# Splitting the evacuation of the attention value products between ScalarE and VectorE

A Trainium2 kernel in raw Bass, reviewed for correctness before it was run.

## The reference

~~~python
import numpy as np
import jax
import jax.numpy as jnp
def _softmax(x, axis=-1):
    return jax.nn.softmax(x, axis=axis)
def _gelu(x):
    return jax.nn.gelu(x, approximate=True)
def _silu(x):
    return jax.nn.silu(x)
def _sigmoid(x):
    return jax.nn.sigmoid(x)
def _layernorm(x, axis=-1, eps=1e-05):
    m = jnp.mean(x, axis=axis, keepdims=True)
    v = jnp.var(x, axis=axis, keepdims=True)
    return (x - m) / jnp.sqrt(v + eps)
def _scatter_add(tgt, idx, src, axis=0):
    return tgt.at[idx].add(src)
def _segment_sum(src, seg, n):
    return jax.ops.segment_sum(src, seg, n)
kernel_name = 'mk_macaron_d1_jaxref_r8_3621d6'
def setup_inputs(seed: int=0):
    np.random.seed(seed)
    _w = jnp.asarray
    def _L0_attn_setup():
        import jax, jax.numpy as jnp
        import numpy as np
        B, N, DE, H, DH = (2, 128, 128, 16, 64)
        DK = H * DH
        MIN_EXP = -30.0
        EPS = 0.0001
        key = jax.random.key(seed)
        ks = jax.random.split(key, 8)
        def g(i, shape, sc=1.0):
            return jax.random.normal(ks[i], shape, jnp.float32) * sc
        freqs = 10000.0 ** (-np.arange(DH // 2, dtype=np.float64) / (DH // 2))
        omega = jnp.asarray(np.tile(freqs[None, :], (H, 1)), jnp.float32)
        return {'x': g(0, (B, N, DE)), 'Wq': g(1, (DE, 2 * DK), 1.0 / np.sqrt(DE)), 'Wk': g(2, (DE, 2 * DK), 1.0 / np.sqrt(DE)), 'Wv': g(3, (DE, 2 * DK), 1.0 / np.sqrt(DE)), 'Wo': g(4, (2 * DK, DE), 1.0 / np.sqrt(2 * DK)), 'omega': omega, 'mu_raw': g(5, (H,)) - 2.0, 'sigma_raw': g(6, (H,)), 'eta_raw': jnp.ones((H,), jnp.float32), 'gamma_raw': jnp.ones((H,), jnp.float32), 'tau': jnp.ones((H,), jnp.float32), 'nu_raw': jnp.ones((H,), jnp.float32) * 4.0}
    _L0_attn_in = _L0_attn_setup()
    def _L0_ffn_setup():
        import jax, jax.numpy as jnp
        import numpy as np
        B, S, D = (4, 256, 128)
        E, K = (8, 2)
        H = 176
        key = jax.random.key(seed)
        kx, kr, k1, k2, k3 = jax.random.split(key, 5)
        s = 0.02
        return {'x': jax.random.normal(kx, (B, S, D), dtype=jnp.float32), 'w_router': jax.random.normal(kr, (E, D), dtype=jnp.float32) * s, 'w1': jax.random.normal(k1, (E, D, H), dtype=jnp.float32) * s, 'w2': jax.random.normal(k2, (E, H, D), dtype=jnp.float32) * s, 'w3': jax.random.normal(k3, (E, D, H), dtype=jnp.float32) * s}
    _L0_ffn_in = _L0_ffn_setup()
    _d = {'L0_attn_x': _L0_attn_in['x'], 'L0_attn_Wq': _L0_attn_in['Wq'], 'L0_attn_Wk': _L0_attn_in['Wk'], 'L0_attn_Wv': _L0_attn_in['Wv'], 'L0_attn_Wo': _L0_attn_in['Wo'], 'L0_attn_omega': _L0_attn_in['omega'], 'L0_attn_mu_raw': _L0_attn_in['mu_raw'], 'L0_attn_sigma_raw': _L0_attn_in['sigma_raw'], 'L0_attn_eta_raw': _L0_attn_in['eta_raw'], 'L0_attn_gamma_raw': _L0_attn_in['gamma_raw'], 'L0_attn_tau': _L0_attn_in['tau'], 'L0_attn_nu_raw': _L0_attn_in['nu_raw'], 'L0_ffn_w_router': _L0_ffn_in['w_router'], 'L0_ffn_w1': _L0_ffn_in['w1'], 'L0_ffn_w2': _L0_ffn_in['w2'], 'L0_ffn_w3': _L0_ffn_in['w3']}
    _x0 = _d['L0_attn_x']
    _d['L0_attn_x'] = jax.random.normal(jax.random.fold_in(jax.random.key(seed), 1), (8, 512, 128), dtype=_x0.dtype)
    del _x0
    return _d
def reference(L0_attn_x, L0_attn_Wq, L0_attn_Wk, L0_attn_Wv, L0_attn_Wo, L0_attn_omega, L0_attn_mu_raw, L0_attn_sigma_raw, L0_attn_eta_raw, L0_attn_gamma_raw, L0_attn_tau, L0_attn_nu_raw, L0_ffn_w_router, L0_ffn_w1, L0_ffn_w2, L0_ffn_w3):
    def _L0_attn_ref(x, Wq, Wk, Wv, Wo, omega, mu_raw, sigma_raw, eta_raw, gamma_raw, tau, nu_raw):
        import jax, jax.numpy as jnp
        import numpy as np
        B, N, DE, H, DH = (2, 128, 128, 16, 64)
        DK = H * DH
        MIN_EXP = -30.0
        EPS = 0.0001
        B_, N_, _ = x.shape
        H_, d_half = omega.shape
        DH_ = 2 * d_half
        DKt = H_ * DH_
        def cproj(W):
            z = x @ W
            D = W.shape[1] // 2
            zc = jax.lax.complex(z[..., :D], z[..., D:])
            return zc.reshape(B_, N_, H_, DH_)
        q, k, v = (cproj(Wq), cproj(Wk), cproj(Wv))
        om = jnp.concatenate([omega, -omega], axis=-1)
        t = jnp.arange(N_, dtype=jnp.float32)
        ang = t[:, None, None] * om[None]
        phase = jax.lax.complex(jnp.cos(ang), jnp.sin(ang))
        qr = q * phase[None]
        kr = k * phase[None]
        mu = jax.nn.sigmoid(mu_raw) + EPS
        dt = jnp.abs(t[:, None] - t[None, :])
        E = jnp.exp(jnp.clip(-mu[:, None, None] * dt[None], MIN_EXP, 0.0))
        s = jnp.einsum('bihd,bjhd->bhij', qr, jnp.conj(kr)).real
        qn = (q.real ** 2 + q.imag ** 2).sum(-1).transpose(0, 2, 1)
        kn = (k.real ** 2 + k.imag ** 2).sum(-1).transpose(0, 2, 1)
        sigma_sq = jax.nn.softplus(sigma_raw)
        eta_sq = jax.nn.softplus(eta_raw)
        gamma_sq = jax.nn.softplus(gamma_raw)
        V = (sigma_sq / (2.0 * mu))[:, None, None] * (1.0 - E * E) + (eta_sq + gamma_sq)[:, None, None]
        maha = jnp.maximum(qn[..., None] + (E * E)[None] * kn[:, :, None, :] - 2.0 * E[None] * s, 0.0) / V[None]
        nu = jax.nn.softplus(nu_raw)
        coef = (-0.5 * tau * (nu + DH_))[None, :, None, None]
        logits = coef * jnp.log1p(maha / nu[None, :, None, None]) - 0.5 * DH_ * jnp.log(V)[None]
        causal = t[:, None] >= t[None, :]
        logits = jnp.where(causal[None, None], logits, -jnp.inf)
        A = jax.nn.softmax(logits, axis=-1)
        out = jnp.einsum('bhij,bjhd->bihd', A.astype(v.dtype), v)
        y = jnp.concatenate([out.real.reshape(B_, N_, DKt), out.imag.reshape(B_, N_, DKt)], axis=-1)
        return y @ Wo
    def _L0_ffn_ref(x, w_router, w1, w2, w3):
        import jax, jax.numpy as jnp
        import numpy as np
        B, S, D = (4, 256, 128)
        E, K = (8, 2)
        H = 176
        bsz, seqlen, dim = x.shape
        xf = x.reshape(-1, dim)
        scores = jax.nn.softmax(xf @ w_router.T, axis=-1)
        expert_weights, expert_indices = jax.lax.top_k(scores, K)
        h = jax.nn.silu(jnp.einsum('td,edh->eth', xf, w1)) * jnp.einsum('td,edh->eth', xf, w3)
        y = jnp.einsum('eth,ehd->etd', h, w2)
        y_t = jnp.swapaxes(y, 0, 1)
        sel = jnp.take_along_axis(y_t, expert_indices[:, :, None], axis=1)
        out = jnp.sum(expert_weights[:, :, None] * sel, axis=1)
        return out.reshape(bsz, seqlen, dim)
    x = L0_attn_x
    x = x + 0.5 * _L0_ffn_ref(_layernorm(x, axis=-1), L0_ffn_w_router, L0_ffn_w1, L0_ffn_w2, L0_ffn_w3)
    x = x + _L0_attn_ref(_layernorm(x, axis=-1), L0_attn_Wq, L0_attn_Wk, L0_attn_Wv, L0_attn_Wo, L0_attn_omega, L0_attn_mu_raw, L0_attn_sigma_raw, L0_attn_eta_raw, L0_attn_gamma_raw, L0_attn_tau, L0_attn_nu_raw)
    x = x + 0.5 * _L0_ffn_ref(_layernorm(x, axis=-1), L0_ffn_w_router, L0_ffn_w1, L0_ffn_w2, L0_ffn_w3)
    return x
_drawn_inputs = setup_inputs
def setup_inputs(seed=0):
    import zlib
    import numpy as np
    out = dict(_drawn_inputs(seed))
    spreads = {'L0_attn_eta_raw': (1.0, 0.6),
     'L0_attn_gamma_raw': (1.0, 0.6),
     'L0_attn_tau': (1.0, 0.2),
     'L0_attn_nu_raw': (4.0, 0.6)}
    factors = {'L0_ffn_w_router': 8.0, 'L0_ffn_w1': 8.0, 'L0_ffn_w2': 8.0, 'L0_ffn_w3': 8.0}
    for name, (base, spread) in spreads.items():
        noise = np.random.default_rng([zlib.crc32(name.encode()), seed]).standard_normal(out[name].shape)
        drawn = base * np.exp(spread * noise) if base else spread * noise
        out[name] = jnp.asarray(drawn.astype(out[name].dtype))
    for name, factor in factors.items():
        out[name] = (out[name] * factor).astype(out[name].dtype)
    return out
~~~

## The kernel before

This version passed the check below.

Parts that the change does not touch are left out, as marked.

~~~python
from contextlib import ExitStack
import numpy as np
import concourse.bass as bass
from concourse import mybir
F32 = mybir.dt.float32
F32R = mybir.dt.float32r
ALU = mybir.AluOpType
ACT = mybir.ActivationFunctionType
AX = mybir.AxisListType
P = 128
D = 128
B, N = 8, 512
TILES = N // P
TT = B * TILES
H, DH = 16, 64
NE, FH = 8, 176
HC = NE * FH // P
LN_EPS = 1e-5
MU_EPS = 1e-4
MIN_EXP = -30.0
MASKED = -1e18
COEF_MIN = 1e-20
HIGHEST = 3.0e38
OFF = {0: 0, 2: 128, 3: 512, 1: 1024}
ORDER = (0, 2, 3, 1)
SW = 1280
(NEG_MU, NEG_A, A_PLUS_B, LAM_SCALE, NEG_LN_NU, INV_COEF, COEF, NEG_NU_A, NEG_COEF, U_MIN) = range(10)
NPAR = 10
TWO_PI_HI, TWO_PI_MID = 6.28125, 0.0019350051879882812
TWO_PI_LO = float(2 * np.pi - TWO_PI_HI - TWO_PI_MID)
ROUND_MAGIC = 12582912.0
PI_BELOW = 3.1415925
# ... lines 33 to 59 left out
def dense_phase(nc, s, layer):
    first, last_phase = layer == 0, layer == 1
    tag = f"_d{layer}"
    with ExitStack() as ctx:
        sb = lambda name, shape, dt=F32: ctx.enter_context(nc.sbuf_tensor(name + tag, shape, dt))
        sem = lambda name: s.D1[name] if last_phase and name in s.D1 else ctx.enter_context(nc.semaphore(name + tag))
# ... lines 66 to 71 left out
        GT = 3 * TILES
# ... lines 73 to 125 left out
        SLOTS = B * HC
        COPY, TURN, ADD, STATS, AGGR = range(1, 6)
        GROUPS = ((0, 2), (2, 5), (5, 8))
        TURN_AT = {2: 6, 3: 8, 4: 10, 5: 38, 6: 40, 7: 42}
        LOGIT_AT = {2: 12, 3: 12, 4: 13, 5: 45, 6: 45, 7: 46}
        ROUTE_AT = (None, 13, 46)
        EXP_AT = (None, 14, 47)
        EXPAND_AT = {b: (b - 1) * HC + 8 for b in range(2, B)}
        SPREAD_AT = {b: (b - 1) * HC + 9 for b in range(1, B)}
        REFINED = {1: 2, 2: 3, 5: 4, 7: 5}
        AGAIN_AT = {0: 51, 1: 53, 2: 62, 3: 76, 4: 82, 5: 84} if first else {}
        VALUE_AT = (24, 34, 56, 67) if first else ()
        PIECES = ((0, 2), (2, 5), (5, HC))
# ... lines 139 to 214 left out
        def _(pe):
            def turn_x(j, bank):
                pe.wait_ge(xn_act, j + 1 if first else j - 1)
                if j < 2:
                    pe.wait_ge(xn_dve, j + 1)
                else:
                    pe.wait_ge(xlo_done, j)
                for q in range(TILES):
# ... lines 223 to 237 left out
            def spread(b):
                if b == 0:
                    pe.wait_ge(wexp_first, 1)
                else:
                    pe.wait_ge(wexp_act, b)
                    wait(pe, hid_done, (b - 1) * HC)
# ... lines 244 to 341 left out
            if first:
                turn_y(B - 1)
            for half in range(0 if first else 2):
                pe.wait_ge(y_out, B + half)
                for k in (2 * half, 2 * half + 1):
# ... lines 347 to 360 left out
        def _(a):
# ... lines 362 to 366 left out
            def copy_out(c):
                a.wait_ge(y_slot, (c + 1) * HC)
                wait(a, y_turned, c)
                a.activation(yT[:], y_bank[c % 2], ACT.Copy, scale=0.5).then_inc(y_out, 1)
            def root(n, b0, b1):
                nc.scalar.preload_act_table_set("natural_log_exp_and_others")
# ... lines 373 to 387 left out
            def high(j, bank):
                b = j % B
                a.wait_ge(xt_done, j + 1)
                a.activation(s.xT[0][:, b * N:(b + 1) * N], bank, ACT.Copy).then_inc(xhi_done, 1)
            def exponentials(g):
                n = (GROUPS[g][1] - GROUPS[g][0]) * TILES
                a.wait_ge(gap_done, g + 1)
                a.activation(e_s[:, 0:n], gap[:, 0:n], ACT.Exp).then_inc(exp_done, 1)
            def expand(b):
                a.wait_ge(w_done, group_of(b) + 1)
                wait(a, wb_done, b - 1)
                a.activation(wexp[:, b % 2], w[:, tiles(b, b + 1)].unsqueeze(3).broadcast_to([P, TILES, NE, P // NE]),
                             ACT.Copy).then_inc(wexp_act, 1)
            def weights_high(n):
                cols = slice(PIECES[n][0] * P, PIECES[n][1] * P)
                a.activation(s.w13[0][:].rearrange("p (a c) -> p a c", a=2)[:, :, cols], w13_raw[:, :, cols],
                             ACT.Copy).then_inc(w13_hi, 1)
            def down_high(n):
                cols = slice(PIECES2[n][0] * P, PIECES2[n][1] * P)
                a.activation(s.w2s[0][:, cols], w2_raw[:, cols], ACT.Copy).then_inc(w2_hi, 1)
            def angles(g):
                a.wait_ge(angle_in, 32)
# ... lines 410 to 419 left out
            if first:
# ... lines 421 to 428 left out
                a.wait_ge(wr_in, 32)
                a.activation(s.wr[:, 0:NE], wr_raw[:], ACT.Copy).then_inc(wr_hi, 1)
                root(0, 0, 2)
                a.wait_ge(rstd_done, 1)
# ... lines 433 to 445 left out
                a.activation(wexp[:, 0], w[:, tiles(0, 1)].unsqueeze(3).broadcast_to([P, TILES, NE, P // NE]),
                             ACT.Copy).then_inc(wexp_first, 1)
            expand(1)
            for e in range(SLOTS):
# ... lines 450 to 453 left out
                wait(a, y_slot, e - 1)
                a.activation(hid_hi[:, par], hid[:, par], ACT.Copy).then_inc(hi_done, 1)
                if c > 0 and k == COPY:
                    copy_out(c - 1)
# ... lines 458 to 474 left out
                for j0, table in ((0, TURN_AT), (B, AGAIN_AT)):
                    b = at(table, e + 2)
                    if b is not None:
                        a.wait_ge(rstd_done, (2 if b < 5 else 3) if j0 == 0 else 4 + b // 3)
                        normalise(j0 + b, 0, TILES // 2)
                    b = at(table, e + 1)
                    if b is not None:
                        normalise(j0 + b, TILES // 2, TILES)
                if first and e == 83:
                    a.wait_ge(s.S["w_in"], 16)
                    a.activation(s.wqk0[0], s.wqk_raw, ACT.Copy).then_inc(s.S["w_hi"], 1)
                for g in range(4 if first else 0):
                    if e == (0, 1, 3, 12)[g]:
                        angles(g)
# ... lines 489 to 496 left out
                if e - 1 in VALUE_AT:
                    a.wait_ge(wv_t, VALUE_AT.index(e - 1) + 1)
                    wait(a, wp_mm, VALUE_AT.index(e - 1))
                    a.activation(wvT[:], value_bank(VALUE_AT.index(e - 1)), ACT.Copy).then_inc(wv_sb, 1)
                if e - 2 in VALUE_AT:
                    g = VALUE_AT.index(e - 2)
                    a.wait_ge(wp_mm, g + 1)
                    a.activation(s.wp[0][:, g * N:(g + 1) * N], value_bank(g), ACT.Copy).then_inc(wp_hi, 1)
            if first:
                nc.scalar.preload_act_table_set("natural_log_exp_and_others")
# ... lines 507 to 516 left out
                a.activation(s.knorm, s.p6[:], ACT.Identity,
                             bias=s.hp0[:, NEG_NU_A:NEG_NU_A + 1]).then_inc(s.S["norm_done"], 1)
            for half in range(0 if first else 2):
                cols = slice(half * N // 2, (half + 1) * N // 2)
                a.wait_ge(y_slot, SLOTS)
                a.wait_ge(y_turned, B - 1)
                a.activation(yT[:, cols], y_bank[(B - 1) % 2][:, cols], ACT.Copy, scale=0.5).then_inc(y_out, 1)
        @block.gpsimd
        def _(g):
# ... lines 526 to 553 left out
        def _(v):
# ... lines 555 to 666 left out
            def wrap(g, part):
# ... lines 668 to 673 left out
                elif part < 5:
                    size_ = (TWO_PI_HI, TWO_PI_MID, TWO_PI_LO)[part - 2]
                    op = stt(angle[:, g], cos_t[:, g], -size_, angle[:, g], ALU.mult, ALU.add)
                else:
                    op = ts(angle[:, g], angle[:, g], PI_BELOW, -PI_BELOW, ALU.min, ALU.max)
                op.then_inc(wrap_done, 1)
# ... lines 680 to 868 left out
            if first:
# ... lines 870 to 876 left out
                tt(two(s.by_sin), two(s.pQK[:]), both(s.sin0), ALU.mult).then_inc(s.S["bs_done"], 1)
            for half in range(0 if first else 2):
                v.wait_ge(y_turned, B + half)
                xc = s.x_sb[:, TT - TILES + 2 * half:TT - TILES + 2 * half + 2, :]
                tt(xc, w_bank[half][:, half * N // 2:(half + 1) * N // 2].rearrange("p (a b) -> p a b", a=2), xc,
                   ALU.add).then_inc(x_done, 1)
def attention_phase(nc, s):
    PAIRS = H * B
    with ExitStack() as ctx:
        sb = lambda name, shape, dt=F32: ctx.enter_context(nc.sbuf_tensor(name, shape, dt))
        sem = lambda name: ctx.enter_context(nc.semaphore(name))
# ... lines 888 to 897 left out
        probT = [sb(f"probT{k}", [P, SW]) for k in range(2)]
        val_even = [sb(f"val_even{k}", [P, N]) for k in range(3)]
        val_odd = [sb(f"val_odd{b}", [P, N]) for b in range(B)]
        nmax = sb("nmax", [P, TILES])
        rsum = sb("rsum", [P, 4, TILES])
        rinv = sb("rinv", [P, 4, TILES])
        stats = sb("stats_at", [P, TILES, 6])
        S = s.S
# ... lines 906 to 912 left out
        def lam(h):
            return lam1[:] if h % 2 else lam_even[h // 2 % 2]
        def far(h):
            return decay[h % 2][:, span(TILES - 1)] if h % 2 or h == 0 else s.far_even
        def hp(h, k):
            return s.params[:, h, k:k + 1]
        HALVES = ((slice(0, N), ORDER[:2]), (slice(N, SW), ORDER[2:]))
        LATE = slice(6 * TILES, 8 * TILES)
        late_xn = (val_odd[6], val_odd[7])
        scratch = s.p7[:, N - 4 * TILES:N - 2 * TILES], s.p7[:, N - 2 * TILES:N]
        FIRST, STEPS, TAIL = -1, 2 * B, 5
        def steps(eng, a_step):
            for r in range(FIRST, PAIRS + TAIL):
                a_step(max(r, 0) // STEPS, r - max(r, 0) // STEPS * STEPS)
        def live(i, r):
            return not isinstance(i, int) or 0 <= i * 16 + r < PAIRS
        def parity(r):
            return (r // B) % 2
        def values_made(i, r):
            return i * B + (r // 16) * B + (r % B + 1 if parity(r) == 0 else B)
        FRONT, EXP, HALF, LOW, SQUARE, LN, MASK = (1, 2), (2, 3), (3, 6), (4, 7), (3, 5), (4, 6), (6, 7)
        WEIGHTS, TRIG, EXPAND = (1, 5), (1, 9), (3, 8)
        D = s.D1
# ... lines 936 to 947 left out
        def _(sp):
            def load_weights(h):
                wait(sp, S["w_lo"], h)
                apart(sp, S["sp_passed"])
                sp.dma_start(wqk_raw[:], s.wqk[h]).then_inc(S["w_in"], 16)
            def load_trig(h):
                par = h % 2
                wait(sp, S["cos_done"], (h - 1) * B)
                apart(sp, S["sp_passed"])
                for q, table in enumerate((1, 2, 2, 1)):
                    rows = slice(q * DH // 2, (q + 1) * DH // 2)
                    sp.dma_start(cos[par][rows, :], s.trig_d[0, h]).then_inc(trig_in[par], 16)
                    sp.dma_start(sin[par][rows, :], s.trig_d[table, h]).then_inc(trig_in[par], 16)
            def expand(h):
                par = h % 2
                wait(sp, S["decay_done"], h + 1)
                apart(sp, S["sp_passed"])
                wait(sp, S["t_done"], 2 * (h - 1) * B)
                for I in range(TILES - par):
                    sp.dma_start(decay[par][:, span(I)], far(h)[:, near(I)]).then_inc(expanded[par], 16)
            def a_step(i, r):
                c = r + 2
                if live(i, c):
                    n = i * 16 + c
                    wait(sp, S["rot_done"], n)
                    apart(sp, S["sp_passed"])
                    wait(sp, S["bs_done"], n + 1)
                    sp.dma_start(crossed[0:DH, :], by_sin[DH:P, :]).then_inc(S["crossed_in"], 16)
# ... lines 976 to 981 left out
                    expand(building(EXPAND, i, r))
            steps(nc.sync, a_step)
        @block.tensor
        def _(pe):
            def scores(i, r):
                n = i * 16 + r
                wait(pe, S["rot_done"], n + 1)
                wait(pe, S["trc_done"], n - 1)
                for I in ORDER:
                    last = pe.matmul(s.pS[:, span(I)], rot[:, I * P:(I + 1) * P], rot[:, N:N + (I + 1) * P],
                                     start=True, stop=True)
                last.then_inc(S["s_done"], 1)
            def norms(i, r):
                n = i * 16 + r
                wait(pe, S["sq_done"], n + 1)
                wait(pe, S["norm_done"], n)
                wait(pe, S["qn_done"], n)
                if n == PAIRS - 1:
                    pe.wait_ge(D["rstd_done"], 1)
                if live(i, r - 2) and parity(r - 2) == 0:
                    wait(pe, S["val_done"], values_made(i, r - 2))
                pe.matmul(s.p6[:], s.ones[:], squares[:, N:2 * N], start=True, stop=True).then_inc(S["kn_done"], 1)
                for I in range(TILES):
                    last = pe.matmul(s.p5[:, I:I + 1], squares[:, I * P:(I + 1) * P], s.ones[:, 0:1],
                                     start=True, stop=True)
                last.then_inc(S["q2_done"], 1)
            def project(i, r):
                n, par, b = i * 16 + r, parity(r), r % B
                if b == 0:
                    wait(pe, S["w_hi"], i * 2 + r // B + 1)
                    wait(pe, S["w_lo"], i * 2 + r // B + 1)
                wait(pe, S["sq_done"], n)
                if n in (6, 7):
                    pe.wait_ge(S["late_lo"], n - 5)
                toks = slice(b * N, (b + 1) * N)
                for j in range(2):
                    last = mm3(pe, s.pQK[:, j * N:(j + 1) * N], tuple(w[:, j * P:(j + 1) * P] for w in wqk[par]),
                               (s.xT[0][:, toks], s.xT[1][:, toks]), True, True)
                last.then_inc(S["qk_done"], 1)
            def keep_busy(bank, count):
                for k in range(count):
                    pe.matmul(bank, s.xT[0][:, 7 * N:7 * N + P], s.xT[0][:, 7 * N:8 * N], start=True, stop=True)
            def turn(i, r):
                n = i * 16 + r
                wait(pe, S["exp_done"], n + 1)
                for k, (half, _) in enumerate(HALVES):
                    if live(i, r + 1):
                        wait(pe, S["t_done"], 2 * (n + 1) + k + 1)
                    for col in range(half.start, half.stop, P):
                        last = pe.transpose(s.pS[:, col:col + P], z[:, col:col + P], s.ident[:])
                last.then_inc(S["tr_done"], 1)
            def values(i, r):
                b = r % B
                if live(i, r + 1):
                    wait(pe, S["qn_done"], i * 16 + r + 2)
                    wait(pe, S["norm_done"], i * 16 + r + 2)
                wo = tuple(w[:, bass.ds((i * 2 + r // B) * P, 2 * P)] for w in s.wp)
                for J in range(TILES):
                    t = slice((b * TILES + J) * P, (b * TILES + J + 1) * P)
                    last = mm3(pe, s.pV[:, 2 * J * P:2 * (J + 1) * P], (s.xT[0][:, t], s.xT[1][:, t]), wo, True, True)
                last.then_inc(S["v_done"], 1)
            def turn_x(j):
                pe.wait_ge(S["late_xn"], j + 1)
# ... lines 1045 to 1065 left out
            def head_products(bank):
                pe.wait_ge(D["xlo_done"], 2)
                xT = (s.xT[0][:, 0:N], s.xT[1][:, 0:N])
                for j, cols in enumerate((slice(0, P), slice(HC * P, (HC + 1) * P))):
                    last = mm3(pe, bank[:, j * N:(j + 1) * N], tuple(h[:, cols] for h in s.w13), xT, True, True)
                last.then_inc(D["guw_done"], 1)
            def head_products_next(bank):
                pe.wait_ge(S["trc_done"], PAIRS)
                xT = (s.xT[0][:, 0:N], s.xT[1][:, 0:N])
                for j, cols in enumerate((slice(P, 2 * P), slice((HC + 1) * P, (HC + 2) * P))):
                    last = mm3(pe, bank[:, j * N:(j + 1) * N], tuple(h[:, cols] for h in s.w13), xT, True, True)
                last.then_inc(D["guw_done"], 1)
            def head_spread():
                pe.wait_ge(D["wexp_first"], 1)
                for q in range(TILES):
                    last = pe.transpose(s.p5[:, q * P:(q + 1) * P],
                                        s.wexp1[:, 0, q].rearrange("p e j -> p (e j)"), s.ident[:])
                last.then_inc(D["wb_done"], 1)
            def weigh(i, r):
                n = i * 16 + r
                if n == 0:
                    pe.wait_ge(S["late_lo"], 2)
                wait(pe, S["trc_done"], n + 1)
                wait(pe, S["acc_done"], n)
                wait(pe, S["val_done"], values_made(i, r))
                val = val_even[r % B % 3] if parity(r) == 0 else val_odd[r % B]
                turned = probT[r % 2]
                for I in range(TILES):
                    for J in range(I + 1):
                        last = pe.matmul(s.p7[:, I * P:(I + 1) * P], turned[:, OFF[I] + J * P:OFF[I] + (J + 1) * P],
                                         val[:, J * P:(J + 1) * P], start=(J == 0), stop=(J == I))
                last.then_inc(S["av_done"], 1)
            def a_step(i, r):
                n = i * 16 + r
                if live(i, r):
                    scores(i, r)
                if n == PAIRS - 1:
                    head_turn(0)
                    head_turn(1)
                if live(i, r + 1) and (i, r) != (0, -1):
                    norms(i, r + 1)
                if live(i, r + 2) and (i, r) != (0, -1):
                    project(i, r + 2)
                if i == 0 and r in (0, 1):
                    turn_x(r)
                if n == PAIRS - 2:
# ... lines 1112 to 1114 left out
                if n == PAIRS - 1:
                    pe.wait_ge(S["norm_done"], PAIRS)
                    keep_busy(s.p6, 6)
                if live(i, r - 1) and n != PAIRS:
                    turn(i, r - 1)
                if n == PAIRS - 1:
                    keep_busy(s.p6, 6)
                if live(i, r) and parity(r) == 0:
                    values(i, r)
                if live(i, r - 2):
                    weigh(i, r - 2)
                if n == PAIRS - 1:
# ... lines 1127 to 1136 left out
        def _(a):
            def build(part, h):
# ... lines 1139 to 1141 left out
                elif part == LN:
# ... lines 1143 to 1145 left out
                    a.wait_ge(S["decay2_done"], h + 1)
                    wait(a, S["zred_done"], 2 * (h - (1 if h % 2 else 3)) * B)
                    a.activation(lam(h), decay2[:], ACT.Ln, bias=hp(h, A_PLUS_B), scale=hp(h, NEG_A)).then_inc(S["lnv_done"], 1)
            def soften(i, r):
                n = i * 16 + r
                wait(a, S["rinv_done"], n - 3)
                for k, (_, pieces) in enumerate(HALVES):
                    a.wait_ge(S["zred_done"], 2 * n + k + 1)
                    for I in pieces:
# ... lines 1155 to 1162 left out
            def clamp(i, r):
                n = i * 16 + r
                wait(a, S["qn_done"], n + 1)
                for k, (_, pieces) in enumerate(HALVES):
                    wait(a, S["t_done"], 2 * n + k + 1)
                    for I in pieces:
                        last = a.activation(u[:, span(I)], u[:, span(I)], ACT.Relu, bias=qnorm[:, r % 2, I:I + 1])
                    last.then_inc(S["relu_done"], 1)
            def turned_out(i, r):
                n = i * 16 + r
                wait(a, S["tr_done"], n + 1)
                wait(a, S["av_done"], n - 1)
                a.activation(probT[r % 2][:], s.pS[:, 0:SW], ACT.Copy).then_inc(S["trc_done"], 1)
            def logs(i, r):
                n, h = i * 16 + r, i * 2 + r // B
                for k, (half, _) in enumerate(HALVES):
                    a.wait_ge(S["relu_done"], 2 * n + k + 1)
                    a.activation(u[:, half], u[:, half], ACT.Ln, bias=hp(h, U_MIN)).then_inc(S["ln_done"], 1)
            def square(i, r):
                n = i * 16 + r
                wait(a, S["cos_done"], n + 1)
                wait(a, S["q2_done"], n)
                a.activation(squares[:], s.pQK[:], ACT.Square).then_inc(S["sq_done"], 1)
            def values_out(i, r):
                a.wait_ge(S["v_done"], values_made(i, r))
                if live(i, r - 3):
                    wait(a, S["av_done"], i * 16 + r - 2)
                for h, val in enumerate((val_even[r % B % 3], val_odd[r % B])):
                    last = a.activation(val[:].rearrange("p (j d) -> p j d", j=TILES),
                                        s.pV[:].rearrange("p (j h d) -> p h j d", j=TILES, h=2)[:, h], ACT.Copy)
                last.then_inc(S["val_done"], 1)
            def late_normalise(j):
                a.wait_ge(S["late_rstd"], 1)
                for q in range(TILES):
                    k = j * TILES + q
                    last = a.activation(late_xn[j][:, q * P:(q + 1) * P], s.x_sb[:, 6 * TILES + k, :], ACT.Identity,
                                        bias=s.late_shift[:, k:k + 1], scale=s.late_rstd[:, k:k + 1])
                last.then_inc(S["late_xn"], 1)
            def late_high(j):
                a.wait_ge(S["late_xt"], j + 1)
                a.activation(s.xT[0][:, (6 + j) * N:(7 + j) * N], s.p7[:], ACT.Copy).then_inc(S["late_hi"], 1)
            def head_root(n, b0, b1):
                at_ = slice(b0 * TILES, b1 * TILES)
                a.wait_ge(D["var_done"], n + 1)
                a.activation(s.root1[:, at_], s.var1[:, at_], ACT.Ln).then_inc(D["ln_done"], 1)
                a.wait_ge(D["ln_done"], n + 1)
                a.activation(s.root1[:, at_], s.root1[:, at_], ACT.Exp, scale=-0.5).then_inc(D["root_done"], 1)
            def head_high(j):
                a.wait_ge(D["xt_done"], j + 1)
                a.activation(s.xT[0][:, j * N:(j + 1) * N], head_x[j], ACT.Copy).then_inc(D["xhi_done"], 1)
            def a_step(i, r):
                n = i * 16 + r
                if live(i, r - 1):
                    soften(i, r - 1)
                if n == PAIRS - 3:
                    head_root(0, 0, 2)
                if n == PAIRS:
                    a.wait_ge(D["gap_done"], 1)
                    a.activation(s.e_s1[:, pair], s.gap1[:, pair], ACT.Exp).then_inc(D["exp_done"], 1)
                    head_root(1, 2, 5)
                if live(i, r + 1) and (i, r) != (0, -1):
                    key_norms(i, r + 1)
                if n == PAIRS - 1:
# ... lines 1226 to 1229 left out
                if i == 0 and r == 0:
                    late_normalise(0)
                if live(i, r):
                    clamp(i, r)
                if live(i, r - 1):
                    turned_out(i, r - 1)
                if live(i, r):
                    logs(i, r)
                if i == 0 and r in (0, 1):
# ... lines 1239 to 1241 left out
                for part in (EXP, LN):
                    if building(part, i, r):
                        build(part, building(part, i, r))
                if live(i, r + 2):
                    square(i, r + 2)
                if live(i, r) and parity(r) == 0:
                    values_out(i, r)
                if n == PAIRS:
# ... lines 1250 to 1254 left out
        def _(g):
            def build_first():
                g.wait_ge(S["lnv_done"], 1)
                apart(g, S["pool_passed"])
                g.tensor_scalar(lam(0), lam(0), hp(0, LAM_SCALE), hp(0, NEG_LN_NU), ALU.mult, ALU.add).then_inc(S["lam0_done"], 1)
            def rotate(i, r):
# ... lines 1261 to 1265 left out
            def spread(i, r):
                n, par = i * 16 + r, parity(r)
                wait(g, S["decay_done"], i * 2 + r // B + 1)
                wait(g, expanded[par], 48 * (i + r // 16 + 1) if par else 64 * (i + r // 16))
                wait(g, S["norm_done"], n + 1)
                wait(g, S["w_done"], n)
# ... lines 1272 to 1274 left out
            def a_step(i, r):
                if live(i, r + 1):
                    if (i, r) != (0, -1):
                        rotate(i, r + 1)
# ... lines 1279 to 1283 left out
        def _(v):
            def build_front(h):
                if h % 2:
                    wait(v, S["norm_done"], (h - 1) * B)
                else:
                    wait(v, expanded[0], 64 * (h // 2 - 1))
                v.tensor_scalar(far(h), s.dist[:, span(TILES - 1)], hp(h, NEG_MU), MIN_EXP, ALU.mult,
# ... lines 1291 to 1312 left out
            def peaks(i, r):
                n, h = i * 16 + r, i * 2 + r // B
                v.wait_ge(S["lam_done"], h + 1)
                wait(v, S["exp_done"], n)
                wait(v, S["tr_done"], n)
                for k, (_, pieces) in enumerate(HALVES):
                    v.wait_ge(S["ln_done"], 2 * n + k + 1)
                    apart(v, S["dve_passed"])
                    for I in pieces:
                        last = v.tensor_tensor_reduce(z[:, span(I)], u[:, span(I)], lam(h)[:, near(I)],
                                                      hp(h, NEG_COEF), HIGHEST, ALU.add, ALU.min,
                                                      nmax[:, I:I + 1])
                    last.then_inc(S["zred_done"], 1)
            def distances(i, r):
                n, par = i * 16 + r, parity(r)
                wait(v, S["s_done"], n + 1)
                wait(v, S["ek_done"], n + 1)
                v.scalar_tensor_tensor(s.pS[:, 0:SW], s.pS[:, 0:SW], -2.0, ek[:], ALU.mult, ALU.add).then_inc(S["w_done"], 1)
                wait(v, S["w_done"], n + 1)
                wait(v, S["zred_done"], 2 * n)
                for half, _ in HALVES:
                    v.tensor_tensor(u[:, half], s.pS[:, half], decay[par][:, half], ALU.mult).then_inc(S["t_done"], 1)
            def query_norms(i, r):
                n, h = i * 16 + r, i * 2 + r // B
                wait(v, S["q2_done"], n + 1)
                wait(v, S["relu_done"], 2 * (n - 1))
                v.tensor_scalar(qnorm[:, r % 2, :], s.p5[:, 0:TILES], hp(h, NEG_NU_A), None, ALU.subtract).then_inc(S["qn_done"], 1)
            def inverse(i, r):
                v.wait_ge(S["exp_done"], i * 16 + r + 1)
                v.reciprocal(rinv[:, r % 4, :], rsum[:, r % 4, :]).then_inc(S["rinv_done"], 1)
            def accumulate(i, r, tiles=range(TILES)):
                n, b = i * 16 + r, r % B
                v.wait_ge(S["av_done"], n + 1)
                v.wait_ge(S["rinv_done"], n + 1)
                for I in tiles:
                    xt = s.x_sb[:, b * TILES + I, :]
                    last = v.scalar_tensor_tensor(xt, s.p7[:, I * P:(I + 1) * P], rinv[:, r % 4, I:I + 1], xt,
                                                  ALU.mult, ALU.add)
                if TILES - 1 in tiles:
                    last.then_inc(S["acc_done"], 1)
            def moments(r, n):
                b = r % B
                v.wait_ge(S["acc_done"], n + 1)
                for I in range(TILES):
                    last = v.bn_stats(stats[:, I, :], s.x_sb[:, b * TILES + I, :])
                last.then_inc(S["stat_done"], 1)
                v.wait_ge(S["stat_done"], n + 1 - (H - 1) * B)
                for I in range(TILES):
                    last = v.bn_aggr(s.mv[:, b * TILES + I, :], stats[:, I, :])
                last.then_inc(S["mv_done"], 1)
            def turn_parts(i, r):
                n, par = i * 16 + r, parity(r)
                wait(v, S["qk_done"], n + 1)
                wait(v, trig_in[par], (i + r // 16) * 128 + 128)
# ... lines 1367 to 1455 left out
            def a_step(i, r):
                n = i * 16 + r
                if n == PAIRS:
                    accumulate(i, r - 3)
                if live(i, r - 1):
                    peaks(i, r - 1)
                if i == 0 and r in (1, 2):
                    late_low(r - 1)
                if live(i, r):
                    if live(i, r - 3):
                        accumulate(i, r - 3, range(TILES // 2))
                    distances(i, r)
                if n == PAIRS - 1:
                    head_low(0)
                    head_low(1)
                if live(i, r + 1):
                    query_norms(i, r + 1)
                if live(i, r - 3) and n != PAIRS:
                    accumulate(i, r - 3, range(TILES // 2 if live(i, r) else 0, TILES))
                if n == PAIRS:
                    head_gap()
                    head_first()
                if isinstance(i, int) and (H - 1) * B <= i * 16 + r - 3 < PAIRS:
                    moments(r - 3, i * 16 + r - 3)
                if live(i, r + 2):
                    turn_parts(i, r + 2)
                if live(i, r - 1):
                    inverse(i, r - 1)
                if building(FRONT, i, r):
                    build_front(building(FRONT, i, r))
                if building(HALF, i, r):
                    build_half(building(HALF, i, r))
                if building(LOW, i, r):
                    build_low(building(LOW, i, r))
                if building(SQUARE, i, r):
                    build_square(building(SQUARE, i, r))
                if building(MASK, i, r):
                    build_back(building(MASK, i, r))
                if i == 0 and r == -1:
                    late_refine()
                if i == 0 and r == 0:
                    build_back(0)
                if n == PAIRS - 4:
                    head_variance(0, 2)
                if n == PAIRS - 3:
                    head_refine()
                if n == PAIRS - 2:
                    head_normalise()
                if n == PAIRS - 1:
                    head_variance(2, 5)
                if n == PAIRS + 1:
                    head_second()
                    head_weights()
            steps(nc.vector, a_step)
def program(nc, args, out):
    with ExitStack() as ctx:
        sb = lambda name, shape, dt=F32: ctx.enter_context(nc.sbuf_tensor(name, shape, dt))
        ps = lambda name, shape: ctx.enter_context(nc.psum_tensor(name, shape, F32))
        s = Shared(args, out)
        s.trig_d = nc.dram_tensor("trig_d", [3, H, DH // 2, N], F32, kind="Internal").ap()
# ... lines 1516 to 1528 left out
        s.pS = ps("pS", [P, 3 * N])
        s.pQK = ps("pQK", [P, 2 * N])
        s.pV = ps("pV", [P, 2 * N])
        s.p5, s.p6, s.p7 = s.pV[:, 0:N], s.pV[:, N:2 * N], ps("p7", [P, N])
        s.early = sb("early", [P, 3 * HC * P + 16 * N])
        at = [0]
        def part(n):
            at[0] += n
            return s.early[:, at[0] - n:at[0]]
        s.decay0, s.decay2, s.lam0, s.cos0, s.sin0 = part(SW), part(N), part(N), part(N), part(N)
        s.wqk_raw = part(2 * P)
        s.wqk0 = [sb(f"wqk0_{h}", [P, 2 * P], F32R)[:] for h in ("hi", "lo")]
        s.hp0 = part(NPAR)
        s.far_even = part(N)
        s.late_var, s.late_root, s.late_rstd, s.late_shift = (part(2 * TILES) for _ in range(4))
        at[0] = 3 * HC * P
        s.by_sin, s.by_cos, s.crossed, s.squares, s.rot = (part(2 * N) for _ in range(5))
        s.u, s.z, s.knorm = part(SW), part(SW), part(N)
        names = ("w_in trig_in0 trig_in1 w_hi w_lo hp_done arg_done decay_done decay2_done lnv_done lam0_done "
                 "lam_done qk_done bs_done crossed_in cos_done sq_done rot_done norm_done q2_done qn_done kn_done "
                 "ek_done s_done w_done t_done relu_done ln_done zred_done exp_done v_done "
                 "val_done tr_done trc_done av_done rinv_done acc_done stat_done dve_passed pool_passed sp_passed "
                 "late_stat late_mv late_var late_ln late_root late_rstd late_step late_xn late_xt late_hi late_lo mv_done expanded0 expanded1")
        s.S = {n: ctx.enter_context(nc.semaphore(n)) for n in names.split()}
        names = ("guw_done silu_done var_done ln_done root_done rstd_done xn_dve xt_done xhi_done xlo_done "
                 "logit_done gap_done exp_done w_done wexp_first wb_done head_step")
        s.D1 = {n: ctx.enter_context(nc.semaphore(n + "_d1")) for n in names.split()}
        at[0] = 0
        s.xn1 = part(2 * N).rearrange("p (j q t) -> p j q t", j=2, q=TILES)
        at[0] = SW
        s.var1, s.root1, s.rstd1, s.shift1 = (part(TT) for _ in range(4))
        s.sm1 = part(4 * 3 * TILES).rearrange("p (k t) -> p k t", k=4)
        s.gap1, s.e_s1, s.second1 = (part(3 * TILES * NE).rearrange("p (t e) -> p t e", e=NE) for _ in range(3))
        s.w1_ = part(TT * NE).rearrange("p (t e) -> p t e", e=NE)
        at[0] = 3 * HC * P + 2 * N
        s.wexp1 = part(2 * N).rearrange("p (a t e j) -> p a t e j", a=2, t=TILES, e=NE)
        at[0] = 3 * HC * P + 10 * N
        s.silu1 = part(2 * N).rearrange("p (a t) -> p a t", a=2)
        dense_phase(nc, s, 0)
        attention_phase(nc, s)
        dense_phase(nc, s, 1)
def kernel(**inputs):
    import concourse.bacc as bacc
# ... lines 1572 to 1601 left out
    args = {n: nc.dram_tensor(f"in_{n}", v.shape, F32, kind="ExternalInput").ap() for n, v in arrays.items()}
    out = nc.dram_tensor("out_x", (B, N, D), F32, kind="ExternalOutput").ap()
# ... lines 1604 to 1607 left out
~~~

## The change

The value products of an even/odd head pair land together in `pV`, and ScalarE copied both halves into SBUF. This version leaves the even head's half on ScalarE and moves the odd head's half to VectorE, which shortens ScalarE's share of each even step. A new semaphore, `val_odd_done`, tells TensorE when the odd copy has landed and when `pV` may be overwritten. The odd copy also waits on `av_done`, so that each `val_odd[b]` is not replaced before its last use.

~~~diff
--- before.py
+++ after.py
@@ -999,8 +999,9 @@
                 if n == PAIRS - 1:
                     pe.wait_ge(D["rstd_done"], 1)
                 if live(i, r - 2) and parity(r - 2) == 0:
                     wait(pe, S["val_done"], values_made(i, r - 2))
+                    wait(pe, S["val_odd_done"], values_made(i, r - 2))
                 pe.matmul(s.p6[:], s.ones[:], squares[:, N:2 * N], start=True, stop=True).then_inc(S["kn_done"], 1)
                 for I in range(TILES):
                     last = pe.matmul(s.p5[:, I:I + 1], squares[:, I * P:(I + 1) * P], s.ones[:, 0:1],
                                      start=True, stop=True)
@@ -1086,9 +1087,9 @@
                 if n == 0:
                     pe.wait_ge(S["late_lo"], 2)
                 wait(pe, S["trc_done"], n + 1)
                 wait(pe, S["acc_done"], n)
-                wait(pe, S["val_done"], values_made(i, r))
+                wait(pe, S["val_done" if parity(r) == 0 else "val_odd_done"], values_made(i, r))
                 val = val_even[r % B % 3] if parity(r) == 0 else val_odd[r % B]
                 turned = probT[r % 2]
                 for I in range(TILES):
                     for J in range(I + 1):
@@ -1186,12 +1187,11 @@
             def values_out(i, r):
                 a.wait_ge(S["v_done"], values_made(i, r))
                 if live(i, r - 3):
                     wait(a, S["av_done"], i * 16 + r - 2)
-                for h, val in enumerate((val_even[r % B % 3], val_odd[r % B])):
-                    last = a.activation(val[:].rearrange("p (j d) -> p j d", j=TILES),
-                                        s.pV[:].rearrange("p (j h d) -> p h j d", j=TILES, h=2)[:, h], ACT.Copy)
-                last.then_inc(S["val_done"], 1)
+                a.activation(val_even[r % B % 3][:].rearrange("p (j d) -> p j d", j=TILES),
+                             s.pV[:].rearrange("p (j h d) -> p h j d", j=TILES, h=2)[:, 0],
+                             ACT.Copy).then_inc(S["val_done"], 1)
             def late_normalise(j):
                 a.wait_ge(S["late_rstd"], 1)
                 for q in range(TILES):
                     k = j * TILES + q
@@ -1336,8 +1336,13 @@
                 n, h = i * 16 + r, i * 2 + r // B
                 wait(v, S["q2_done"], n + 1)
                 wait(v, S["relu_done"], 2 * (n - 1))
                 v.tensor_scalar(qnorm[:, r % 2, :], s.p5[:, 0:TILES], hp(h, NEG_NU_A), None, ALU.subtract).then_inc(S["qn_done"], 1)
+            def values_odd(i, r):
+                v.wait_ge(S["v_done"], values_made(i, r))
+                wait(v, S["av_done"], i * 16 + r - 7)
+                v.tensor_copy(val_odd[r % B][:].rearrange("p (j d) -> p j d", j=TILES),
+                              s.pV[:].rearrange("p (j h d) -> p h j d", j=TILES, h=2)[:, 1]).then_inc(S["val_odd_done"], 1)
             def inverse(i, r):
                 v.wait_ge(S["exp_done"], i * 16 + r + 1)
                 v.reciprocal(rinv[:, r % 4, :], rsum[:, r % 4, :]).then_inc(S["rinv_done"], 1)
             def accumulate(i, r, tiles=range(TILES)):
@@ -1490,8 +1495,10 @@
                 if building(SQUARE, i, r):
                     build_square(building(SQUARE, i, r))
                 if building(MASK, i, r):
                     build_back(building(MASK, i, r))
+                if live(i, r) and parity(r) == 0:
+                    values_odd(i, r)
                 if i == 0 and r == -1:
                     late_refine()
                 if i == 0 and r == 0:
                     build_back(0)
@@ -1546,9 +1553,9 @@
         s.u, s.z, s.knorm = part(SW), part(SW), part(N)
         names = ("w_in trig_in0 trig_in1 w_hi w_lo hp_done arg_done decay_done decay2_done lnv_done lam0_done "
                  "lam_done qk_done bs_done crossed_in cos_done sq_done rot_done norm_done q2_done qn_done kn_done "
                  "ek_done s_done w_done t_done relu_done ln_done zred_done exp_done v_done "
-                 "val_done tr_done trc_done av_done rinv_done acc_done stat_done dve_passed pool_passed sp_passed "
+                 "val_done val_odd_done tr_done trc_done av_done rinv_done acc_done stat_done dve_passed pool_passed sp_passed "
                  "late_stat late_mv late_var late_ln late_root late_rstd late_step late_xn late_xt late_hi late_lo mv_done expanded0 expanded1")
         s.S = {n: ctx.enter_context(nc.semaphore(n)) for n in names.split()}
         names = ("guw_done silu_done var_done ln_done root_done rstd_done xn_dve xt_done xhi_done xlo_done "
                  "logit_done gap_done exp_done w_done wexp_first wb_done head_step")
~~~

## The check

The check is the build for the chip, then a run in the instruction-level simulator with its race detector on. The run must end, and the outputs must be finite and agree with the reference within bounds. The ways it can end:

A. it passes
B. a data race: two accesses to the same memory (SBUF, PSUM or DRAM) that nothing orders, a PSUM bank conflict among them
C. a semaphore race: a wait that different increments can meet, or an increment or clear that is not ordered with a wait and can change what the wait sees
D. deadlock or hang: instructions wait on each other for ever, whether the build finds the cycle, the simulator stops, or the run times out
E. NaN or inf turns up in an output or on the way
F. wrong values: finite, but they differ from the reference by more than the check allows
G. a read of memory that was never written or still holds another tile's data, or an access out of bounds
H. the build refuses the kernel: no space, an operand or instruction that the hardware rules do not allow, or a check of the builder such as low-precision accumulation
I. the chip stops the program with an error

## The review, before the run

**Counts of `val_odd_done`.** `values_odd` runs under `live(i, r) and parity(r) == 0`, the same condition as `values` on TensorE. That gives 8 increments per `i` and 64 in all.
- `values_made` gives `i*8 + b + 1` for an even step and `(i+1)*8` for an odd one.
- For the wrapped calls `weigh(i, -2)` and `weigh(i, -1)` it gives `i*8`, and `parity(-2)` is 1, so the odd semaphore is chosen.
- Every target can be reached, and only VectorE increments the semaphore. Safe.

**Reuse of `val_odd[b]`.** It is written at step `(i, b)` and read by `weigh(i, 8+b)`, whose completion makes `av_done` equal `i*16 + b + 9`. The next write, at `(i+1, b)`, waits for `(i+1)*16 + b - 7`, the same number. Safe.

**First write of `val_odd[6]` and `val_odd[7]`.** These hold `late_xn`, written by ScalarE and read by `turn_x` at steps 0 and 1. TensorE issues `values(0, 6)` later, so `v_done` at 7 carries that order to VectorE. Safe.

**`val_even`.** Its writer, its `av_done` wait and its `val_done` readers are unchanged. Safe.

**`pV` overwritten by TensorE.** `p5` and `p6` are the two banks of `pV`. `norms(i, r)` now waits on both `val_done` and `val_odd_done` for `r - 2` before either bank is written. The later `values` follows in TensorE order. ScalarE's next read of `p6` and VectorE's next read of `p5` come after those `norms`. Safe.

**Deadlock.** `values_odd(r)` blocks VectorE until `values(r)` finishes.
- That product needs `qn_done` at `n+2` and, through `turn(r-1)`, `t_done` of step `r`. Both come from VectorE earlier in the same step.
- It needs `norm_done` at `n+2` and `exp_done` at `n` from ScalarE, which rest on `peaks(r-1)`, also earlier on VectorE.
- At step 0 the copy precedes `build_back(0)`, but no `turn` is live then, so `v_done` 1 does not need `lam_done`.
- At step 1 `turn_x(1)` belongs to the chain, and `late_low(0)` already precedes the copy.

No cycle found.

**Shapes and numerics.** Source and destination are both `[P, 4, 128]` fp32, with one PSUM input and an SBUF output. The values match the old copy, and no unwritten bytes are read.

**ScalarE against VectorE inside `pV`: least trusted.** The even half is `rearrange("p (j h d) -> p h j d", ...)[:, 0]` and the odd half is `[:, 1]`. Per partition, `pV` holds 1024 fp32 values in two 512-value banks. Head 0 occupies columns 0–127, 256–383, 512–639 and 768–895; head 1 occupies the rest. Each copy therefore reads both banks on all 128 partitions.

ScalarE's copy starts after `a.wait_ge(S["v_done"], ...)` and VectorE's after `v.wait_ge(S["v_done"], ...)`. The other waits, on `av_done`, also come from TensorE. VectorE never waits on this step's `val_done`, and ScalarE never waits on `val_odd_done`.

`square(r+2)` orders only VectorE's earlier `turn_parts(r+2)` before `values_out(r)`; `values_odd(r)` follows `turn_parts` in VectorE's stream. Joins such as `norms` on TensorE come after both reads. The VectorE `build_*` calls at steps 1 to 7 move its start further, so timing gives no guarantee either.

The Trainium skill's page "PSUM — Partial Sum Buffer" says two engines may not use one bank and quadrant at once. It includes a ScalarE read with a VectorE read, even at disjoint columns. Elsewhere the kernel keeps such reads apart: `square` waits on `cos_done` before ScalarE reads `pQK` behind VectorE. Formerly both `pV` reads sat on ScalarE, so no ordering was needed.

The remaining doubt is whether the detector counts two reads of one bank as a conflict. If it counts only pairs with a write, the version passes.

Chances: A 0.30, B 0.61, C 0.02, D 0.03, E 0.005, F 0.01, G 0.01, H 0.01, I 0.005.

Forecast: B.

## The result

The version failed with a data race.

~~~text
PsumBankConflict: PSUM bank conflict (core 0): Activation READ(pV) and the earlier DVE READ(pV) both use PSUM bank 5, partitions 0-31, and nothing orders them: the earlier instruction is DVE instruction #520 and engine Activation is only synchronized with DVE instructions through #519. Two engines may not access one 2048-byte PSUM bank within the same 32-partition quadrant at the same time, reads included and whether or not their bytes overlap (here partitions 0-127 on DVE and 0-127 on Activation): the bank is one single-ported RAM per partition and the hardware does not arbitrate. On trn2 the NEFF runs to completion and NRT reports TRAINIUM_NC_ERROR_TYPE_PSUM_COLLISION (NRT_EXEC_COMPLETED_WITH_ERR, code 1004), a colliding read can return corrupted data and a colliding Activation or DVE write is mostly dropped; measured for every pairing of a PE write, an Activation read or write and a DVE read or write in one block, clean across quadrants and across banks. Order the two with a semaphore wait, or put them on different banks. (neuron-cc's scheduler fences such pairs, in a pass concourse does not run; Tile serializes the accesses to each PSUM bank.)
Prior Instruction I-17001 : DVE TensorCopy wait:S[v_done]>=1 out=[dt.float32@val_odd0_set:[[512, 128], [1, 512]]] in=[dt.float32@pV_set+128:[[1024, 128], [256, 4], [1, 128]]]  update:S[val_odd_done]++1
Current Instruction I-11733 : ACT Activation wait:S[v_done]>=1 out=[dt.float32@val_even0_set:[[512, 128], [1, 512]]] in=[dt.float32@pV_set:[[1024, 128], [256, 4], [1, 128]], 0, 1, 0] func=ActivationFunctionType.Copy  update:S[val_done]++1
~~~

## The repair

A later version passed the same check. Against the failing version:

~~~diff
--- before.py
+++ after.py
@@ -1332,19 +1332,19 @@
                 wait(v, S["zred_done"], 2 * n)
                 for half, _ in HALVES:
                     v.tensor_tensor(u[:, half], s.pS[:, half], decay[par][:, half], ALU.mult).then_inc(S["t_done"], 1)
             def query_norms(i, r):
                 n, h = i * 16 + r, i * 2 + r // B
                 wait(v, S["q2_done"], n + 1)
                 wait(v, S["relu_done"], 2 * (n - 1))
                 v.tensor_scalar(qnorm[:, r % 2, :], s.p5[:, 0:TILES], hp(h, NEG_NU_A), None, ALU.subtract).then_inc(S["qn_done"], 1)
             def values_odd(i, r):
-                v.wait_ge(S["v_done"], values_made(i, r))
+                v.wait_ge(S["val_done"], values_made(i, r))
                 wait(v, S["av_done"], i * 16 + r - 7)
                 v.tensor_copy(val_odd[r % B][:].rearrange("p (j d) -> p j d", j=TILES),
                               s.pV[:].rearrange("p (j h d) -> p h j d", j=TILES, h=2)[:, 1]).then_inc(S["val_odd_done"], 1)
             def inverse(i, r):
                 v.wait_ge(S["exp_done"], i * 16 + r + 1)
                 v.reciprocal(rinv[:, r % 4, :], rsum[:, r % 4, :]).then_inc(S["rinv_done"], 1)
             def accumulate(i, r, tiles=range(TILES)):
                 n, b = i * 16 + r, r % B
                 v.wait_ge(S["av_done"], n + 1)
~~~

## Why

**The pair.** Before the change, one ScalarE loop copied both halves of `pV`, so no ordering between the two reads was needed. The change leaves the even half in `values_out` on ScalarE and gives the odd half to `values_odd` on VectorE. ScalarE's copy is gated by `a.wait_ge(S["v_done"], values_made(i, r))`, and VectorE's by `v.wait_ge(S["v_done"], values_made(i, r))`. TensorE's last value product meets both waits at once. The other waits in the two functions are on `av_done`, which TensorE also increments.

**The trip.** Both printed instructions wait on `v_done >= 1`. For an even step `values_made` is `i*8 + b + 1`, so the value 1 means `i = 0`, `b = 0`. This is the first pair the change creates, and the destinations `val_odd0` and `val_even0` agree.

**The banks.** Both reads have the pattern `[[1024, 128], [256, 4], [1, 128]]`, one from offset 0 and one from offset 128. A 2 KiB bank holds 512 fp32 values. The even read takes columns 0–127 and 256–383 of the first bank, and 512–639 and 768–895 of the second. The odd read takes the columns between. The columns are disjoint, but both reads use both banks on all partitions. `pS` has three banks and `pQK` two, so `pV` starting at bank 5 fits the message.

**The message.** The VectorE copy is DVE instruction #520, and ScalarE is synchronized only through #519. In VectorE's `a_step`, `values_odd` comes after `turn_parts`. The call just before `values_out` in ScalarE's `a_step` is `square`, which waits on `cos_done`. That fits an edge ending just short of the copy. The lines that increment `cos_done` are left out, so which instruction #519 is stays open. In the other direction, no printed VectorE wait is on `val_done`. Printed joins, such as `norms` on TensorE and ScalarE's wait on `zred_done` in `soften` one step later, come after both reads.

**The repair.** One line changes: `values_odd` now has `v.wait_ge(S["val_done"], values_made(i, r))`. `val_done` is incremented by ScalarE's even copy itself, on its completion, once per even step. The target `i*8 + b + 1` is therefore the count after this step's even copy, and VectorE's read starts only when ScalarE's is over.

The wait on `v_done` is not lost, because the even copy waited for the same `v_done` value before it ran. The next ScalarE read of these banks is also ordered. It follows a later write by `norms` or `values` on TensorE, and `norms` waits on `val_odd_done`.

This is a real ordering on every even step, so it cures the fault and does not merely silence the check. It also makes the two copies of one step run one after the other.

The `av_done` wait in `values_odd`, the second wait in `norms` and the new choice of semaphore in `weigh` are unchanged by the repair. They guard other hazards: reuse of `val_odd`, overwriting of `pV`, and reading a copy before it has landed.

**Not settled.** The report names one pair only. By the printed code each of the 64 even steps has the same gap, but no run shows the later ones. Ordering the pair the other way, with ScalarE waiting on `val_odd_done`, might serve too (not run). The cost in time is not shown.

## On a chip

It could do harm when the two copies read the same bank at the same time, which nothing prevents. The Trainium skill's page "PSUM — Partial Sum Buffer" reports that a ScalarE read against a VectorE read of one bank and quadrant, even at disjoint columns, raised `PSUM_COLLISION` on trn2, with status 1004 and mostly wrong data for the colliding readers. Whether these two copies would overlap on a chip is not run.

## The review in hindsight

The forecast was right in letter and place. What decided it was working out that "Each copy therefore reads both banks on all 128 partitions" and then looking for an edge in both directions: "VectorE never waits on this step's `val_done`, and ScalarE never waits on `val_odd_done`." The repair adds the first of those two edges.

The review also saw that ordering from `square` stops before `values_odd` in VectorE's stream. That is consistent with the message's "through #519".

Two flaws are small. It kept 0.30 for a pass on the doubt whether two reads count as a conflict, although the skill page it relied on counts reads against reads and the choice for B named PSUM bank conflicts. It also cited the `cos_done` wait as keeping ScalarE's read of `pQK` behind VectorE's as though the lines were visible. The increment of `cos_done` is in lines left out, so that was an inference.

## What to carry to other kernels

When work on a PSUM tensor is split between ScalarE and VectorE, list the 2 KiB banks and 32-partition quadrants each instruction touches, and require a semaphore edge between any two on different engines that share a bank within a quadrant, even if both only read and their columns are disjoint. Two waits on the same producer order each consumer after the producer but not against each other. Two PSUM reads on one engine need no ordering, but moving one of them to another engine can create the need: if the two share a bank within a quadrant, an order must come from a wait or a barrier.
